# Multi-head masked cross-attention with output projection, residual and layer norm

A Trainium2 kernel in raw Bass, and a series of changes to it. Each change is traced through the code, then its result is given.

The kernel covers 16 sequences of 512 rows and 16 heads by one static schedule, `PLAN`, and every engine walks the same units y from `START` to `END`. The tensor engine computes scores twice, once into the two `ring` banks for the row maxima and once into `exp_banks` for the exponentials, and it also turns maxima and masks, sums probabilities and runs the projections in two halves through `proj_bank`. The vector engine drains `ring` and does the row statistics, the scalar engine seeds `exp_banks`, takes exponentials and evacuates projections, gpsimd splits low parts, adds probabilities and finishes output rows, and SP moves the data. Order between engines comes from counting semaphores only: each `ring` item has a number in `PLAN.ring`, and `ring_filled` and `ring_free` are compared with that number.

## The inputs

The reference program's inputs, by name, type and shape:

~~~text
x: float32 [16, 512, 512]
ctx_1024: float32 [16, 512, 512]
mask_BxSxS2_ik1: int32 [16, 512, 512]
L0_xattn_Wq: float32 [512, 512]
L0_xattn_bq: float32 [512]
L0_xattn_Wk: float32 [512, 512]
L0_xattn_bk: float32 [512]
L0_xattn_Wv: float32 [512, 512]
L0_xattn_bv: float32 [512]
L0_xattn_Wo: float32 [512, 512]
L0_xattn_bo: float32 [512]
L0_xattn_ln_g: float32 [512]
L0_xattn_ln_b: float32 [512]
~~~

## The kernel

This version passes the check below.

~~~python
from contextlib import ExitStack
import concourse.bass as bass
from concourse import mybir
FP32 = mybir.dt.float32
FP32R = mybir.dt.float32r
BF16 = mybir.dt.bfloat16
INT32 = mybir.dt.int32
ALU = mybir.AluOpType
ACT = mybir.ActivationFunctionType
NB = 16
L = 512
H = 512
P = 128
NH = 16
D = H // NH
HG = P // D
NG = NH // HG
NC = L // P
NK = H // P
EPS = 1e-5
SCALE = float(D) ** -0.5
MASKED = -float(2 ** 60)
LOWEST = -3.0e38
FULL = 16
UPS = NG * NC
UNITS = NB * UPS
GROUPS = NB * NG
LOOK = 6
START = -13
END = UNITS + 15
KS, QS, PS, CS = 4, 3, 4, 6
class Plan:
    SLOT = {2: ("K", 0, 3), 6: ("K", 1, 0), 10: ("K", 1, 1), 14: ("K", 1, 2),
            3: ("Q", 0, 3), 7: ("Q", 1, 0), 11: ("Q", 1, 1), 15: ("Q", 1, 2),
            12: ("V", 1, 0), 13: ("V", 1, 1), 0: ("V", 0, 2), 1: ("V", 0, 3),
            4: ("O", -1, 0), 5: ("O", -1, 1), 8: ("O", -1, 2), 9: ("O", -1, 3)}
    CASTS = {3: ((0, 0), (0, 1)), 4: ((0, 2), (0, 3)), 5: ((1, 0), (1, 1)), 6: ((1, 2), (1, 3))}
    def __init__(self):
        self.at, self.no, self.qk, self.v, self.o, self.unit = {}, {}, {}, {}, {}, {}
        self.qk_list = []
        for y in range(START, END):
            kind, seq, n = self.SLOT[y % UPS]
            seq += y // UPS
            if not 0 <= seq < NB:
                continue
            tile = (kind, seq, n)
            self.at[y], self.unit[tile] = tile, y
            self.no[tile] = len(self.no)
            if kind in "QK":
                self.qk[tile] = len(self.qk_list)
                self.qk_list.append(tile)
            else:
                kinds = self.v if kind == "V" else self.o
                kinds[tile] = len(kinds)
        self.ring = {}
        for y in range(START, END):
            for item in (self.score(y, 0), self.score(y, 1), self.score(y, 2), self.score(y, 3),
                         self.sums(y), self.mask(y), self.maxes(y)):
                if item:
                    self.ring[item] = len(self.ring)
    def score(self, y, h):
        a = y + LOOK
        return ("A", a // NC, a % NC, h) if 0 <= a < UNITS else None
    def sums(self, y):
        g, k = divmod(y - 4, NC)
        return ("S", g) if k == 0 and 0 <= g < GROUPS else None
    def maxes(self, y):
        g, k = divmod(y + 1, NC)
        return ("X", g) if k == 0 and 0 <= g < GROUPS else None
    def mask(self, y):
        s, kc = divmod(y + 3, UPS)
        return ("M", s, kc) if kc < NC and 0 <= s < NB else None
    def casts(self, y):
        seq = y // UPS + 1
        return [(seq, use, t) for use, t in self.CASTS.get(y % UPS, ())] if seq < NB else []
    def tile(self, y):
        return self.at.get(y)
    def before(self, tile):
        return self.at[max(y for y in self.at if y < self.unit[tile])]
PLAN = Plan()
def cast_no(seq, use, t):
    return 2 * NK * seq + use * NK + t
def xattn_program(nc, x, xT, cT, mask, WqT, WkT, WvT, WoT, bq, bk, bv, bo, ln_g, ln_b, out):
    w_scratch = nc.dram_tensor("w_scratch", (2 * NG, P, 2, NK, P), FP32, kind="Internal").ap()
    with ExitStack() as ctx:
        def sb(name, shape, dt=FP32):
            return ctx.enter_context(nc.sbuf_tensor(name, shape, dt))
        def banks(name, n):
            return ctx.enter_context(nc.psum_tensor(name, [P, n, L], FP32))
        wv_hi, wv_lo = sb("wv_hi", [P, NK, H], FP32R), sb("wv_lo", [P, NK, H], FP32R)
        w_tile = sb("w_tile", [P, 2, 2, NK, P], FP32R)
        wo = sb("wo", [P, NK, H])
        c_hi, c_lo = sb("c_hi", [P, NK, L], FP32R), sb("c_lo", [P, NK, L], FP32R)
        x_hi, x_lo = sb("x_hi", [P, NK, L], FP32R), sb("x_lo", [P, NK, L], FP32R)
        raw = sb("raw", [P, 6, L])
        q = sb("q", [P, QS, 2, L], FP32R)
        k = sb("k", [P, KS, 2, L], FP32R)
        max_rows = sb("max_rows", [P, 2, L], FP32R)
        max_wide = sb("max_wide", [P, NC, HG, D], FP32R)
        minus = sb("minus", [P, P], FP32R)
        v = sb("v", [P, 5, H])
        bias = sb("bias", [P, NC, L], BF16)
        biasT = sb("biasT", [P, NC, L], BF16)
        probs = sb("probs", [P, PS, HG, L])
        total = sb("total", [P, HG, L])
        ctxT = sb("ctxT", [P, CS, L])
        rows = sb("rows", [P, NC, L])
        bo_all = sb("bo_all", [P, H])
        g_all, b_all = sb("g_all", [P, H]), sb("b_all", [P, H])
        recipT = sb("recipT", [P, NK, P])
        ident = sb("ident", [P, P])
        ident_bf = sb("ident_bf", [P, P], BF16)
        ones = sb("ones", [P, D])
        bq_s, bk_s, bv_s = sb("bq_s", [P, NG]), sb("bk_s", [P, NG]), sb("bv_s", [P, NG])
        maxes = sb("maxes", [P, 2, HG * NC])
        recip = sb("recip", [P, L // D])
        stats = sb("stats", [P, 2, 6])
        moments = sb("moments", [P, 2, 2])
        rstd = sb("rstd", [P, 2])
        eps_t, half_t = sb("eps_t", [P, 1]), sb("half_t", [P, 1])
        exp_banks = banks("exp_banks", HG)
        ring = banks("ring", 2)
        ctx_bank = banks("ctx_bank", 1)
        proj_bank = banks("proj_bank", 1)
        def sem(name):
            return ctx.enter_context(nc.semaphore(name))
        wv_loaded, wk_loaded, wq_loaded, wo_loaded = (
            sem("wv_loaded"), sem("wk_loaded"), sem("wq_loaded"), sem("wo_loaded"))
        consts_loaded = sem("consts_loaded")
        consts_made = sem("consts_made")
        w_split = sem("w_split")
        bq_scaled = sem("bq_scaled")
        bv_wide = sem("bv_wide")
        bv_wo = sem("bv_wo")
        bo_ready = sem("bo_ready")
        wk_scratch, wq_scratch = sem("wk_scratch"), sem("wq_scratch")
        seeded = sem("seeded")
        scored = sem("scored")
        exps = sem("exps")
        ctx_mm = sem("ctx_mm")
        ring_filled = sem("ring_filled")
        ring_free = sem("ring_free")
        proj_done = sem("proj_done")
        hi_out, lo_out, v_out, o_out = sem("hi_out"), sem("lo_out"), sem("v_out"), sem("o_out")
        adds = sem("adds")
        sums_recip = sem("sums_recip")
        recip_wide = sem("recip_wide")
        normed = sem("normed")
        max_hi, max_lo = sem("max_hi"), sem("max_lo")
        w_loaded = [sem(f"w_loaded{n}") for n in range(2)]
        raw_loaded = [sem(f"raw_loaded{n}") for n in range(6)]
        rows_loaded = [sem(f"rows_loaded{n}") for n in range(NC)]
        rows_stored = [sem(f"rows_stored{n}") for n in range(NC)]
        hi_split, lo_split, bias_ready = sem("hi_split"), sem("lo_split"), sem("bias_ready")
        row_stats, row_moments = sem("row_stats"), sem("row_moments")
        rows_biased, eps_added, rstd_ready = sem("rows_biased"), sem("eps_added"), sem("rstd_ready")
        row_normed, row_scaled, row_done = sem("row_normed"), sem("row_scaled"), sem("row_done")
        def raw_no(seq, use, t):
            return 3 * NK * seq + use * NK + t
        def raw_wait(eng, seq, use, t):
            n = raw_no(seq, use, t)
            eng.wait_ge(raw_loaded[n % 6], FULL * (n // 6 + 1))
        block = ctx.enter_context(nc.Block())
        @block.sync
        def _(sp):
            for w, dst, done in ((WkT, probs[:, 0], wk_loaded), (WvT, probs[:, 2], wv_loaded),
                                 (WqT, probs[:, 1], wq_loaded), (WoT, wo[:, :, :], wo_loaded)):
                sp.dma_start(dst, w.rearrange("(t p) n -> p t n", p=P)).then_inc(done, FULL)
            for dst, src in ((bq_s, bq), (bk_s, bk), (bv_s, bv), (bo_all, bo), (g_all, ln_g),
                             (b_all, ln_b)):
                sp.dma_start(dst[:, :], src).then_inc(consts_loaded, FULL)
            def load_raw(seq, use, t):
                n = raw_no(seq, use, t)
                before = n - 6
                if before >= 0:
                    s, rest = divmod(before, 3 * NK)
                    if rest < 2 * NK:
                        sp.wait_ge(lo_split, cast_no(s, rest // NK, rest % NK) + 1)
                    else:
                        sp.wait_ge(bias_ready, s * NC + rest % NK + 1)
                dst = raw[:, n % 6] if use < 2 else raw[:, n % 6].bitcast(INT32)
                sp.dma_start(dst, (cT, xT, mask)[use][seq, t * P:(t + 1) * P, :]).then_inc(
                    raw_loaded[n % 6], FULL)
            def scratch(w, parts, count, done):
                sp.wait_ge(w_split, count)
                for n in range(NG):
                    for part in range(2):
                        sp.dma_start(w_scratch[w * NG + n, :, part],
                                     parts[part][:, :, n * P:(n + 1) * P].bitcast(FP32)).then_inc(
                            done, FULL)
            def load_weights(tile):
                i = PLAN.qk[tile]
                if i >= 2:
                    sp.wait_ge(proj_done, PLAN.no[PLAN.qk_list[i - 2]] + 1)
                else:
                    sp.wait_ge(wk_scratch if tile[0] == "K" else wq_scratch, 2 * NG * FULL)
                w = (0 if tile[0] == "K" else NG) + tile[2]
                sp.dma_start(w_tile[:, i % 2].bitcast(FP32), w_scratch[w]).then_inc(
                    w_loaded[i % 2], FULL)
            def load_row(tile):
                n = PLAN.o[tile]
                if n >= NC:
                    sp.wait_ge(rows_stored[n % NC], FULL * (n // NC))
                sp.dma_start(rows[:, n % NC], x[tile[1], tile[2] * P:(tile[2] + 1) * P, :]).then_inc(
                    rows_loaded[n % NC], FULL)
            def store_row(tile):
                n = PLAN.o[tile]
                sp.wait_ge(row_done, n + 1)
                sp.dma_start(out[tile[1], tile[2] * P:(tile[2] + 1) * P, :], rows[:, n % NC]
                             ).then_inc(rows_stored[n % NC], FULL)
            for t in range(NK):
                load_raw(0, 0, t)
            for t in range(2):
                load_raw(0, 1, t)
            scratch(0, (k[:, 0:2].rearrange("p a b n -> p (a b) n"),
                        k[:, 2:4].rearrange("p a b n -> p (a b) n")), 2, wk_scratch)
            scratch(1, (x_hi, x_lo), 5, wq_scratch)
            for y in range(START, END):
                for ahead, kinds in ((2, "QK"), (4, "O")):
                    tile = PLAN.tile(y + ahead)
                    if tile and tile[0] in kinds:
                        if kinds == "O":
                            load_row(tile)
                        else:
                            load_weights(tile)
                seq, at = y // UPS + 1, y % UPS
                if at == 4 and seq < NB:
                    load_raw(seq, 1, 2)
                    load_raw(seq, 1, 3)
                if at == 5 and seq < NB:
                    load_raw(seq, 2, 0)
                    load_raw(seq, 2, 1)
                if at == 6 and seq < NB:
                    load_raw(seq, 2, 2)
                    load_raw(seq, 2, 3)
                if at == 9 and seq + 1 < NB:
                    for t in range(NK):
                        load_raw(seq + 1, 0, t)
                if at == 11 and seq + 1 < NB:
                    for t in range(2):
                        load_raw(seq + 1, 1, t)
                tile = PLAN.tile(y - 5)
                if tile and tile[0] == "O":
                    store_row(tile)
            for n in range(NC):
                sp.wait_ge(rows_stored[n], FULL * NB)
        @block.gpsimd
        def _(pool):
            nc.gpsimd.memset(ident[:, :], 0.0).then_inc(consts_made, 1)
            nc.gpsimd.memset(eps_t[:, :], EPS).then_inc(consts_made, 1)
            nc.gpsimd.memset(half_t[:, :], -0.5).then_inc(consts_made, 1)
            nc.gpsimd.memset(ones[:, :], 1.0).then_inc(consts_made, 1)
            nc.gpsimd.memset(max_wide[:, :, :, :].bitcast(FP32), 0.0).then_inc(consts_made, 1)
            nc.gpsimd.memset(minus[:, :].bitcast(FP32), -1.0).then_inc(consts_made, 1)
            pool.wait_ge(consts_made, 6)
            nc.gpsimd.affine_select(out=ident[:, :], in_=ident[:, :], compare_op=ALU.not_equal,
                                    fill=1.0, base=0, pattern=[[-1, P]],
                                    channel_multiplier=1).then_inc(consts_made, 1)
            pool.wait_ge(consts_made, 7)
            nc.gpsimd.tensor_copy(ident_bf[:, :], ident[:, :]).then_inc(consts_made, 1)
            pool.wait_ge(bo_ready, 1)
            def split_lo(seq, use, t):
                n = cast_no(seq, use, t)
                hi, lo = ((c_hi, c_lo), (x_hi, x_lo))[use]
                pool.wait_ge(hi_split, n + 1)
                nc.gpsimd.tensor_tensor(lo[:, t], raw[:, raw_no(seq, use, t) % 6],
                                        hi[:, t].bitcast(FP32), ALU.subtract).then_inc(lo_split, 1)
            def add_probs(g, k):
                u = g * NC + k
                pool.wait_ge(exps, 2 * u + 2)
                if k == 1:
                    if g >= 1:
                        pool.wait_ge(ring_filled, PLAN.ring["S", g - 1] + 1)
                    first = probs[:, (u - 1) % PS]
                else:
                    pool.wait_ge(adds, 2 * g + 1)
                    first = total[:, :, :]
                nc.gpsimd.tensor_tensor(total[:, :, :], first, probs[:, u % PS],
                                        ALU.add).then_inc(adds, 1)
            def inverse_deviation(tile):
                n = PLAN.o[tile]
                at = slice(n % 2, n % 2 + 1)
                pool.wait_ge(row_moments, n + 1)
                if n >= 2:
                    pool.wait_ge(row_normed, n - 1)
                nc.gpsimd.tensor_tensor(rstd[:, at], moments[:, n % 2, 1:2], eps_t[:, :],
                                        ALU.add).then_inc(eps_added, 1)
                pool.wait_ge(eps_added, n + 1)
                nc.gpsimd.tensor_tensor(rstd[:, at], rstd[:, at], half_t[:, :],
                                        ALU.pow).then_inc(rstd_ready, 1)
            def scale_row(tile):
                n = PLAN.o[tile]
                pool.wait_ge(row_normed, n + 1)
                nc.gpsimd.tensor_tensor(rows[:, n % NC], rows[:, n % NC], g_all[:, :],
                                        ALU.mult).then_inc(row_scaled, 1)
                pool.wait_ge(row_scaled, n + 1)
                nc.gpsimd.tensor_tensor(rows[:, n % NC], rows[:, n % NC], b_all[:, :],
                                        ALU.add).then_inc(row_done, 1)
            for y in range(START, END):
                for cast in PLAN.casts(y - 1):
                    split_lo(*cast)
                tile = PLAN.tile(y)
                if tile and tile[0] == "O":
                    n = PLAN.o[tile]
                    pool.wait_ge(rows_loaded[n % NC], FULL * (n // NC + 1))
                    nc.gpsimd.tensor_tensor(rows[:, n % NC], rows[:, n % NC], bo_all[:, :],
                                            ALU.add).then_inc(rows_biased, 1)
                tile = PLAN.tile(y - 2)
                if tile and tile[0] == "O":
                    inverse_deviation(tile)
                tile = PLAN.tile(y - 4)
                if tile and tile[0] == "O":
                    scale_row(tile)
                g, k = divmod(y - 1, NC)
                if k in (1, 2) and 0 <= g < GROUPS:
                    add_probs(g, k)
        @block.scalar
        def _(act):
            def seed(u, wave):
                s, kc = u // UPS, u % NC
                if u % UPS < NC:
                    act.wait_ge(ring_free, PLAN.ring["M", s, kc] + 1)
                if u >= 1:
                    act.wait_ge(exps, 2 * u - 1 + wave)
                nc.scalar.copy(exp_banks[:, 2 - 2 * wave:4 - 2 * wave, :],
                               biasT[:, kc:kc + 1, :].to_broadcast([P, 2, L])).then_inc(seeded, 1)
            def exp(u, wave):
                act.wait_ge(scored, 2 * u + wave + 1)
                if u >= PS and wave == 0:
                    act.wait_ge(ctx_mm, u - PS + 1)
                    g, kc = divmod(u - PS, NC)
                    if kc == NC - 1:
                        act.wait_ge(ring_filled, PLAN.ring["S", g] + 1)
                    else:
                        act.wait_ge(adds, 2 * g + max(kc, 1))
                nc.scalar.activation(probs[:, u % PS, 2 - 2 * wave:4 - 2 * wave, :],
                                     exp_banks[:, 2 - 2 * wave:4 - 2 * wave, :],
                                     ACT.Exp).then_inc(exps, 1)
            def evacuate(tile):
                kind, seq, n = tile
                act.wait_ge(proj_done, PLAN.no[tile] + 1)
                if kind == "V":
                    m = seq * NC + n
                    if m >= 5:
                        s, kc = divmod(m - 5, NC)
                        act.wait_ge(ctx_mm, s * UPS + 3 * NC + kc + 1)
                    nc.scalar.copy(v[:, m % 5], proj_bank[:, 0]).then_inc(v_out, 1)
                else:
                    b_, to, slots = (bq_s, q, QS) if kind == "Q" else (bk_s, k, KS)
                    g = seq * NG + n
                    if g >= slots:
                        act.wait_ge(scored, 2 * NC * (g - slots + 1))
                    elif kind == "K":
                        act.wait_ge(wk_scratch, 2 * NG * FULL)
                    nc.scalar.activation(to[:, g % slots, 0], proj_bank[:, 0], ACT.Identity,
                                         bias=b_[:, n:n + 1]).then_inc(hi_out, 1)
            def cast(seq, use, t):
                raw_wait(act, seq, use, t)
                if seq:
                    act.wait_ge(proj_done, PLAN.no["KQ"[use], seq - 1, NG - 1] + 1)
                elif use == 1:
                    act.wait_ge(wq_scratch, 2 * NG * FULL)
                nc.scalar.copy((c_hi, x_hi)[use][:, t], raw[:, raw_no(seq, use, t) % 6]
                               ).then_inc(hi_split, 1)
            act.wait_ge(consts_loaded, 6 * FULL)
            act.wait_ge(bq_scaled, 1)
            act.wait_ge(bv_wo, 2)
            for y in range(START, END):
                for wave in range(2):
                    if 0 <= y < UNITS:
                        exp(y, wave)
                    if wave == 0:
                        tile = PLAN.tile(y - 1)
                        if tile and tile[0] != "O":
                            evacuate(tile)
                    if 0 <= y + 1 < UNITS:
                        seed(y + 1, wave)
                for c in PLAN.casts(y):
                    cast(*c)
        @block.vector
        def _(dve):
            def split(src, hi, lo, count):
                nc.vector.tensor_copy(hi, src).then_inc(w_split, 1)
                dve.wait_ge(w_split, count)
                nc.vector.tensor_tensor(lo, src, hi.bitcast(FP32), ALU.subtract).then_inc(w_split, 1)
            dve.wait_ge(wk_loaded, FULL)
            split(probs[:, 0], k[:, 0:2].rearrange("p a b n -> p (a b) n"),
                  k[:, 2:4].rearrange("p a b n -> p (a b) n"), 1)
            dve.wait_ge(wq_loaded, FULL)
            nc.vector.tensor_scalar(probs[:, 1], probs[:, 1], SCALE, None,
                                    ALU.mult).then_inc(w_split, 1)
            dve.wait_ge(w_split, 3)
            split(probs[:, 1], x_hi[:, :, :], x_lo[:, :, :], 4)
            dve.wait_ge(wv_loaded, FULL)
            split(probs[:, 2], wv_hi[:, :, :], wv_lo[:, :, :], 6)
            dve.wait_ge(consts_loaded, 6 * FULL)
            nc.vector.tensor_scalar(bq_s[:, :], bq_s[:, :], SCALE, None,
                                    ALU.mult).then_inc(bq_scaled, 1)
            nc.vector.tensor_copy(recipT[:, :, :], bv_s[:, :].unsqueeze(2).to_broadcast([P, NG, P])
                                  ).then_inc(bv_wide, 1)
            dve.wait_ge(bv_wo, 1)
            nc.vector.tensor_tensor(bo_all[:, :], proj_bank[:, 0], bo_all[:, :],
                                    ALU.add).then_inc(bo_ready, 1)
            dve.wait_ge(consts_made, 8)
            def row_max(y, h):
                item = PLAN.score(y, h)
                if not item:
                    return
                _, g, c, _ = item
                n = PLAN.ring[item]
                dve.wait_ge(ring_filled, n + 1)
                if g % NG == 0:
                    dve.wait_ge(bias_ready, g // NG * NC + c + 1)
                at = c * HG + h
                nc.vector.tensor_tensor_reduce(
                    out=ring[:, n % 2], in0=ring[:, n % 2], in1=bias[:, c], scale=1.0,
                    scalar=LOWEST, op0=ALU.add, op1=ALU.max,
                    accum_out=maxes[:, g % 2, at:at + 1]).then_inc(ring_free, 1)
            def split_max(g):
                dve.wait_ge(ring_free, PLAN.ring["A", g, NC - 1, HG - 1] + 1)
                if g >= 1:
                    dve.wait_ge(ring_filled, PLAN.ring["X", g - 1] + 1)
                row_maxes = maxes[:, g % 2].rearrange("p (c h) -> p c h", c=NC)
                nc.vector.tensor_copy(max_wide[:, :, :, 0], row_maxes).then_inc(max_hi, 1)
                dve.wait_ge(max_hi, g + 1)
                nc.vector.tensor_tensor(max_wide[:, :, :, 1], row_maxes,
                                        max_wide[:, :, :, 0].bitcast(FP32),
                                        ALU.subtract).then_inc(max_lo, 1)
            def copy_max(g):
                n = PLAN.ring["X", g]
                dve.wait_ge(ring_filled, n + 1)
                if g >= 2:
                    dve.wait_ge(scored, 2 * NC * (g - 1))
                nc.vector.tensor_copy(max_rows[:, g % 2], ring[:, n % 2]).then_inc(ring_free, 1)
            def finish_tile(tile):
                kind, seq, n = tile
                if kind == "O":
                    m = PLAN.o[tile]
                    dve.wait_ge(proj_done, PLAN.no[tile] + 1)
                    dve.wait_ge(rows_biased, m + 1)
                    nc.vector.tensor_tensor(rows[:, m % NC], proj_bank[:, 0], rows[:, m % NC],
                                            ALU.add).then_inc(o_out, 1)
                elif kind != "V":
                    b_, to, slots = (bq_s, q, QS) if kind == "Q" else (bk_s, k, KS)
                    at = (seq * NG + n) % slots
                    dve.wait_ge(hi_out, PLAN.qk[tile] + 1)
                    nc.vector.scalar_tensor_tensor(
                        out=to[:, at, 1], in0=proj_bank[:, 0], scalar=b_[:, n:n + 1],
                        in1=to[:, at, 0].bitcast(FP32), op0=ALU.add,
                        op1=ALU.subtract).then_inc(lo_out, 1)
            def turn_sums(g):
                n = PLAN.ring["S", g]
                dve.wait_ge(ring_filled, n + 1)
                if g >= 1:
                    dve.wait_ge(normed, g)
                nc.vector.transpose(recipT[:, :, :].rearrange("p a q -> p (a q)"),
                                    ring[:, n % 2]).then_inc(ring_free, 1)
            def invert_sums(g):
                dve.wait_ge(ring_free, PLAN.ring["S", g] + 1)
                nc.vector.reciprocal(recip[:, :], recipT[:, :, :].rearrange(
                    "p a (b i) -> p (a b) i", i=D)[:, :, 0]).then_inc(sums_recip, 1)
            def widen_recip(g):
                dve.wait_ge(sums_recip, g + 1)
                nc.vector.transpose(
                    recipT[:, :, :].rearrange("p a (b i) -> p (a b) i", i=D),
                    recip[:, :].unsqueeze(2).to_broadcast([P, L // D, D])).then_inc(recip_wide, 1)
            def normalise_ctx(g):
                dve.wait_ge(recip_wide, g + 1)
                if g >= CS:
                    dve.wait_ge(proj_done, PLAN.no["O", (g - CS) // NG, NC - 1] + 1)
                nc.vector.tensor_tensor(ctxT[:, g % CS], ctx_bank[:, 0],
                                        recipT[:, :, :].rearrange("p a q -> p (a q)"),
                                        ALU.mult).then_inc(normed, 1)
            def copy_mask(s, kc):
                n = PLAN.ring["M", s, kc]
                dve.wait_ge(ring_filled, n + 1)
                if s >= 1:
                    dve.wait_ge(seeded, 2 * (s * UPS - NC + kc) + 2)
                nc.vector.tensor_copy(biasT[:, kc], ring[:, n % 2]).then_inc(ring_free, 1)
            def convert_mask(s, c):
                raw_wait(dve, s, 2, c)
                if s >= 1:
                    dve.wait_ge(ring_free, PLAN.ring["A", s * NG - 1, c, HG - 1] + 1)
                    dve.wait_ge(ring_filled, PLAN.ring["M", s - 1, NC - 1] + 1)
                nc.vector.tensor_scalar(bias[:, c], raw[:, raw_no(s, 2, c) % 6].bitcast(INT32),
                                        0.0, MASKED, ALU.is_equal, ALU.mult).then_inc(bias_ready, 1)
            def row_statistics(tile):
                n = PLAN.o[tile]
                dve.wait_ge(o_out, n + 1)
                if n >= 2:
                    dve.wait_ge(row_moments, n - 1)
                nc.vector.bn_stats(stats[:, n % 2], rows[:, n % NC]).then_inc(row_stats, 1)
            def row_aggregate(tile):
                n = PLAN.o[tile]
                dve.wait_ge(row_stats, n + 1)
                if n >= 2:
                    dve.wait_ge(row_normed, n - 1)
                nc.vector.bn_aggr(moments[:, n % 2], stats[:, n % 2]).then_inc(row_moments, 1)
            def normalise_row(tile):
                n = PLAN.o[tile]
                dve.wait_ge(rstd_ready, n + 1)
                dve.wait_ge(row_moments, n + 1)
                nc.vector.tensor_scalar(rows[:, n % NC], rows[:, n % NC], moments[:, n % 2, 0:1],
                                        rstd[:, n % 2:n % 2 + 1], ALU.subtract,
                                        ALU.mult).then_inc(row_normed, 1)
            for y in range(START, END):
                g, at = divmod(y - 5, NC)
                summed = g if at == 0 and 0 <= g < GROUPS else None
                row_max(y, 0)
                if summed is not None:
                    widen_recip(summed)
                row_max(y, 1)
                if summed is not None:
                    normalise_ctx(summed)
                g, at = divmod(y + 2, NC)
                if at == 0 and 0 <= g < GROUPS:
                    split_max(g)
                tile = PLAN.tile(y - 1)
                if tile:
                    finish_tile(tile)
                row_max(y, 2)
                row_max(y, 3)
                if PLAN.sums(y):
                    turn_sums(PLAN.sums(y)[1])
                    invert_sums(PLAN.sums(y)[1])
                if PLAN.mask(y):
                    copy_mask(*PLAN.mask(y)[1:])
                if PLAN.maxes(y):
                    copy_max(PLAN.maxes(y)[1])
                if tile and tile[0] == "O":
                    row_statistics(tile)
                tile = PLAN.tile(y - 2)
                if tile and tile[0] == "O":
                    row_aggregate(tile)
                tile = PLAN.tile(y - 3)
                if tile and tile[0] == "O":
                    normalise_row(tile)
                s, c = divmod(y + 9, UPS)
                if c < NC and 0 <= s < NB:
                    convert_mask(s, c)
        @block.tensor
        def _(pe):
            pe.wait_ge(wo_loaded, FULL)
            pe.wait_ge(bv_wide, 1)
            for t in range(NK):
                mm = nc.tensor.matmul(proj_bank[:, 0], recipT[:, t], wo[:, t], start=t == 0,
                                      stop=t == NK - 1)
            mm.then_inc(bv_wo, 1)
            for b in range(HG):
                mm = nc.tensor.matmul(exp_banks[:, b], wo[:, 0, 0:P], wo[:, 0], start=True, stop=True)
            mm.then_inc(bv_wo, 1)
            pe.wait_ge(bo_ready, 1)
            pe.wait_ge(consts_made, 8)
            pe.wait_ge(w_split, 7)
            def scores(y, wave):
                item = PLAN.score(y, 2 * wave)
                if item:
                    _, g, c, _ = item
                    n = PLAN.ring[item]
                    if n >= 1:
                        pe.wait_ge(ring_free, n)
                    if c == 0 and wave == 0:
                        pe.wait_ge(lo_out, PLAN.qk["Q", g // NG, g % NG] + 1)
                if 0 <= y < UNITS:
                    gb, kc = divmod(y, NC)
                    if kc == 0 and wave == 0:
                        pe.wait_ge(ring_free, PLAN.ring["X", gb] + 1)
                        if gb % NG == 0:
                            pe.wait_ge(lo_out, PLAN.qk["Q", gb // NG, gb % NG] + 1)
                    pe.wait_ge(seeded, 2 * y + wave + 1)
                for part, (a, b) in enumerate(((0, 0), (1, 0), (0, 1), (None, None))):
                    for h in (2 * wave, 2 * wave + 1):
                        if item and part < 3:
                            rows_h = slice(h * D, (h + 1) * D)
                            mm = nc.tensor.matmul(
                                ring[:, (n + h % 2) % 2],
                                q[rows_h, g % QS, a, c * P:(c + 1) * P],
                                k[rows_h, g % KS, b, :], start=part == 0, stop=part == 2)
                    if item and part == 2:
                        mm.then_inc(ring_filled, 2)
                    if not 0 <= y < UNITS:
                        continue
                    for h in (2 - 2 * wave, 3 - 2 * wave):
                        rows_h = slice(h * D, (h + 1) * D)
                        if part < 3:
                            nc.tensor.matmul(
                                exp_banks[:, h], k[rows_h, gb % KS, b, kc * P:(kc + 1) * P],
                                q[rows_h, gb % QS, a, :], start=False, stop=False,
                                skip_group_check=True)
                        else:
                            two = slice(h * D, h * D + 2)
                            mm = nc.tensor.matmul(
                                exp_banks[:, h], minus[two, :], max_rows[two, gb % 2, :],
                                start=False, stop=True, skip_group_check=True)
                    if part == 3:
                        mm.then_inc(scored, 1)
            def context(u):
                g, kc = divmod(u, NC)
                m = g // NG * NC + kc
                pe.wait_ge(exps, 2 * u + 2)
                if kc == 0 and g >= 1:
                    pe.wait_ge(normed, g)
                if g % NG == 0:
                    pe.wait_ge(v_out, m + 1)
                for h in range(HG):
                    col = (g % NG * HG + h) * D
                    mm = nc.tensor.matmul(ctx_bank[h * D:(h + 1) * D, 0], v[:, m % 5, col:col + D],
                                          probs[:, u % PS, h], start=kc == 0, stop=kc == NC - 1)
                mm.then_inc(ctx_mm, 1)
            def sum_probs(g):
                n = PLAN.ring["S", g]
                pe.wait_ge(adds, 2 * g + 2)
                pe.wait_ge(ring_free, n - 1)
                for part, of in enumerate((total, probs[:, (g * NC + 3) % PS])):
                    for h in range(HG):
                        mm = nc.tensor.matmul(ring[h * D:(h + 1) * D, n % 2], ones[:, :], of[:, h],
                                              start=part == 0, stop=part == 1)
                mm.then_inc(ring_filled, 1)
            def turn_maxes(g):
                n = PLAN.ring["X", g]
                pe.wait_ge(max_lo, g + 1)
                pe.wait_ge(ring_free, n - 1)
                for c in range(NC):
                    mm = nc.tensor.transpose(ring[:, n % 2, c * P:(c + 1) * P],
                                             max_wide[:, c].rearrange("p h d -> p (h d)")
                                             .bitcast(FP32), ident[:, :])
                mm.then_inc(ring_filled, 1)
            def turn_mask(s, kc):
                n = PLAN.ring["M", s, kc]
                pe.wait_ge(bias_ready, (s + 1) * NC)
                pe.wait_ge(ring_free, n - 1)
                for c in range(NC):
                    mm = nc.tensor.matmul(ring[:, n % 2, c * P:(c + 1) * P],
                                          bias[:, c, kc * P:(kc + 1) * P], ident_bf[:, :],
                                          start=True, stop=True)
                mm.then_inc(ring_filled, 1)
            def projection(tile, half):
                kind, seq, n = tile
                cols = slice(n * P, (n + 1) * P)
                if half == 0:
                    if PLAN.no[tile]:
                        b = PLAN.before(tile)
                        if b[0] in "QK":
                            pe.wait_ge(lo_out, PLAN.qk[b] + 1)
                        else:
                            pe.wait_ge(v_out if b[0] == "V" else o_out,
                                       (PLAN.v if b[0] == "V" else PLAN.o)[b] + 1)
                    if kind in "QK":
                        i = PLAN.qk[tile]
                        pe.wait_ge(w_loaded[i % 2], FULL * (i // 2 + 1))
                    if kind == "O":
                        pe.wait_ge(normed, (seq + 1) * NG)
                    elif n == 0:
                        pe.wait_ge(lo_split, cast_no(seq, kind == "Q", NK - 1) + 1)
                parts = []
                for t in range(NK):
                    if kind == "O":
                        parts.append((ctxT[:, (seq * NG + t) % CS, cols], wo[:, t]))
                    elif kind == "V":
                        parts += [(c_hi[:, t, cols], wv_hi[:, t]), (c_lo[:, t, cols], wv_hi[:, t]),
                                  (c_hi[:, t, cols], wv_lo[:, t])]
                    else:
                        hi, lo = (x_hi, x_lo) if kind == "Q" else (c_hi, c_lo)
                        wh, wl = w_tile[:, i_of(tile), 0, t], w_tile[:, i_of(tile), 1, t]
                        parts += [(wh, hi[:, t]), (wl, hi[:, t]), (wh, lo[:, t])]
                middle = len(parts) // 2
                for m in range(*((0, middle) if half == 0 else (middle, len(parts)))):
                    a, b = parts[m]
                    mm = nc.tensor.matmul(proj_bank[:, 0], a, b, start=m == 0,
                                          stop=m == len(parts) - 1)
                if half:
                    mm.then_inc(proj_done, 1)
            def i_of(tile):
                return PLAN.qk[tile] % 2
            for y in range(START, END):
                scores(y, 0)
                if PLAN.tile(y - 1):
                    projection(PLAN.tile(y - 1), 1)
                scores(y, 1)
                if 0 <= y - 1 < UNITS:
                    context(y - 1)
                if PLAN.sums(y):
                    sum_probs(PLAN.sums(y)[1])
                if PLAN.tile(y):
                    projection(PLAN.tile(y), 0)
                if PLAN.mask(y):
                    turn_mask(*PLAN.mask(y)[1:])
                if PLAN.maxes(y):
                    turn_maxes(PLAN.maxes(y)[1])
def kernel(x, ctx_1024, mask_BxSxS2_ik1, L0_xattn_Wq, L0_xattn_bq, L0_xattn_Wk, L0_xattn_bk,
           L0_xattn_Wv, L0_xattn_bv, L0_xattn_Wo, L0_xattn_bo, L0_xattn_ln_g, L0_xattn_ln_b):
    import numpy as np
    import concourse.bacc as bacc
    from concourse.bass_utils import run_bass_kernel_spmd
    def a(t):
        return np.asarray(t)
    def columns(t):
        return np.ascontiguousarray(a(t).reshape(NG, P).T)
    def everywhere(t):
        return np.ascontiguousarray(np.broadcast_to(a(t), (P, H)))
    ins = {
        "x_dram": np.ascontiguousarray(a(x)),
        "xT_dram": np.ascontiguousarray(a(x).transpose(0, 2, 1)),
        "cT_dram": np.ascontiguousarray(a(ctx_1024).transpose(0, 2, 1)),
        "mask_dram": np.ascontiguousarray(a(mask_BxSxS2_ik1)),
        "WqT_dram": np.ascontiguousarray(a(L0_xattn_Wq).T),
        "WkT_dram": np.ascontiguousarray(a(L0_xattn_Wk).T),
        "WvT_dram": np.ascontiguousarray(a(L0_xattn_Wv).T),
        "WoT_dram": np.ascontiguousarray(a(L0_xattn_Wo).T),
        "bq_dram": columns(L0_xattn_bq),
        "bk_dram": columns(L0_xattn_bk),
        "bv_dram": columns(L0_xattn_bv),
        "bo_dram": everywhere(L0_xattn_bo),
        "ln_g_dram": everywhere(L0_xattn_ln_g),
        "ln_b_dram": everywhere(L0_xattn_ln_b),
    }
    nc = bacc.Bacc("TRN2", target_bir_lowering=False, num_devices=1)
    aps = [nc.dram_tensor(n, t.shape, mybir.dt.from_np(t.dtype), kind="ExternalInput").ap()
           for n, t in ins.items()]
    aps.append(nc.dram_tensor("out_dram", (NB, L, H), FP32, kind="ExternalOutput").ap())
    xattn_program(nc, *aps)
    r = run_bass_kernel_spmd(nc, [ins], core_ids=[0])
    return r.results[0]["out_dram"]
~~~

## The check

Each version is built for the chip and then run in the instruction-level simulator with its race detector on. The run must end, and the outputs must be finite and agree with the reference within bounds. A version can fail by a data race (a PSUM bank conflict among them), a semaphore race, a deadlock, NaN or inf, wrong values, a read of memory that it has not written, or a refusal by the build. The simulator fills memory that was never written with NaN and refuses most reads of bytes that still belong to an earlier tile.

## Change 1, to the kernel above

~~~diff
--- before.py
+++ after.py
@@ -532,7 +532,7 @@
                 tile = PLAN.tile(y - 2)
                 if tile and tile[0] == "O":
                     row_aggregate(tile)
-                tile = PLAN.tile(y - 3)
+                tile = PLAN.tile(y - 4)
                 if tile and tile[0] == "O":
                     normalise_row(tile)
                 s, c = divmod(y + 9, UPS)
@@ -663,7 +663,7 @@
                         hi, lo = (x_hi, x_lo) if kind == "Q" else (c_hi, c_lo)
                         wh, wl = w_tile[:, i_of(tile), 0, t], w_tile[:, i_of(tile), 1, t]
                         parts += [(wh, hi[:, t]), (wl, hi[:, t]), (wh, lo[:, t])]
-                middle = len(parts) // 2
+                middle = len(parts) // 3
                 for m in range(*((0, middle) if half == 0 else (middle, len(parts)))):
                     a, b = parts[m]
                     mm = nc.tensor.matmul(proj_bank[:, 0], a, b, start=m == 0,
~~~

The change runs `normalise_row` one unit later on the vector engine and moves the split point of each `projection` from half of its matmuls to a third. Two things are to be checked: whether every wait on `row_normed` can still be met in each engine's program order before `END`, and whether the matmuls moved to the second half stay within one accumulation in `proj_bank`.

The last output tile sits at unit 265, since slot 9 of `SLOT` carries sequence 15 at y = 256 + 9. `normalise_row` now reaches it at 269, gpsimd's `scale_row` waits for it in its own unit 269, SP stores at 270, and `END` is 271. Output units run 20, 21, 24, 25, 36, 37, so tile n comes at least four units after tile n - 2. `row_aggregate` and `inverse_deviation` run two units after their tile, which is six or more after tile n - 2, while that tile is normalised four after. `normalise_row` needs `rstd_ready` from two units after the tile. No `row_normed` wait points forward.

`parts` holds 12 entries for K, Q and V and 4 for O, so `middle` becomes 4 and 1. Half 0 still issues m = 0 with `start=m == 0`; half 1 issues the rest and alone raises `proj_done`. Between the halves the tensor engine writes `ring` and `exp_banks`, all other banks. The operand waits stand in half 0, ahead of both halves, and buffers are released by `proj_done`. One accumulation remains.

Verdict: it passes the check.

Result: the version passed the check.

## Change 2, on top of change 1

~~~diff
--- before.py
+++ after.py
@@ -27,14 +27,14 @@
 GROUPS = NB * NG
 LOOK = 6
 START = -13
-END = UNITS + 15
+END = UNITS + 17
 KS, QS, PS, CS = 4, 3, 4, 6
 class Plan:
     SLOT = {2: ("K", 0, 3), 6: ("K", 1, 0), 10: ("K", 1, 1), 14: ("K", 1, 2),
             3: ("Q", 0, 3), 7: ("Q", 1, 0), 11: ("Q", 1, 1), 15: ("Q", 1, 2),
             12: ("V", 1, 0), 13: ("V", 1, 1), 0: ("V", 0, 2), 1: ("V", 0, 3),
             4: ("O", -1, 0), 5: ("O", -1, 1), 8: ("O", -1, 2), 9: ("O", -1, 3)}
-    CASTS = {3: ((0, 0), (0, 1)), 4: ((0, 2), (0, 3)), 5: ((1, 0), (1, 1)), 6: ((1, 2), (1, 3))}
+    CASTS = {3: ((0, 0), (0, 1)), 4: ((0, 2), (0, 3), (1, 0)), 5: ((1, 1), (1, 2)), 6: ((1, 3),)}
     def __init__(self):
         self.at, self.no, self.qk, self.v, self.o, self.unit = {}, {}, {}, {}, {}, {}
         self.qk_list = []
@@ -55,7 +55,7 @@
         self.ring = {}
         for y in range(START, END):
             for item in (self.score(y, 0), self.score(y, 1), self.score(y, 2), self.score(y, 3),
-                         self.sums(y), self.mask(y), self.maxes(y)):
+                         self.mask(y), self.maxes(y), self.sums(y)):
                 if item:
                     self.ring[item] = len(self.ring)
     def score(self, y, h):
@@ -239,7 +239,7 @@
                 if at == 11 and seq + 1 < NB:
                     for t in range(2):
                         load_raw(seq + 1, 1, t)
-                tile = PLAN.tile(y - 5)
+                tile = PLAN.tile(y - 6)
                 if tile and tile[0] == "O":
                     store_row(tile)
             for n in range(NC):
@@ -299,21 +299,21 @@
             for y in range(START, END):
                 for cast in PLAN.casts(y - 1):
                     split_lo(*cast)
+                g, k = divmod(y - 1, NC)
+                if k in (1, 2) and 0 <= g < GROUPS:
+                    add_probs(g, k)
                 tile = PLAN.tile(y)
                 if tile and tile[0] == "O":
                     n = PLAN.o[tile]
                     pool.wait_ge(rows_loaded[n % NC], FULL * (n // NC + 1))
                     nc.gpsimd.tensor_tensor(rows[:, n % NC], rows[:, n % NC], bo_all[:, :],
                                             ALU.add).then_inc(rows_biased, 1)
-                tile = PLAN.tile(y - 2)
+                tile = PLAN.tile(y - 3)
                 if tile and tile[0] == "O":
                     inverse_deviation(tile)
-                tile = PLAN.tile(y - 4)
+                tile = PLAN.tile(y - 5)
                 if tile and tile[0] == "O":
                     scale_row(tile)
-                g, k = divmod(y - 1, NC)
-                if k in (1, 2) and 0 <= g < GROUPS:
-                    add_probs(g, k)
         @block.scalar
         def _(act):
             def seed(u, wave):
@@ -401,7 +401,7 @@
             dve.wait_ge(bv_wo, 1)
             nc.vector.tensor_tensor(bo_all[:, :], proj_bank[:, 0], bo_all[:, :],
                                     ALU.add).then_inc(bo_ready, 1)
-            dve.wait_ge(consts_made, 8)
+            dve.wait_ge(consts_made, 6)
             def row_max(y, h):
                 item = PLAN.score(y, h)
                 if not item:
@@ -499,7 +499,6 @@
             def normalise_row(tile):
                 n = PLAN.o[tile]
                 dve.wait_ge(rstd_ready, n + 1)
-                dve.wait_ge(row_moments, n + 1)
                 nc.vector.tensor_scalar(rows[:, n % NC], rows[:, n % NC], moments[:, n % 2, 0:1],
                                         rstd[:, n % 2:n % 2 + 1], ALU.subtract,
                                         ALU.mult).then_inc(row_normed, 1)
@@ -507,10 +506,9 @@
                 g, at = divmod(y - 5, NC)
                 summed = g if at == 0 and 0 <= g < GROUPS else None
                 row_max(y, 0)
+                row_max(y, 1)
                 if summed is not None:
                     widen_recip(summed)
-                row_max(y, 1)
-                if summed is not None:
                     normalise_ctx(summed)
                 g, at = divmod(y + 2, NC)
                 if at == 0 and 0 <= g < GROUPS:
@@ -520,13 +518,13 @@
                     finish_tile(tile)
                 row_max(y, 2)
                 row_max(y, 3)
-                if PLAN.sums(y):
-                    turn_sums(PLAN.sums(y)[1])
-                    invert_sums(PLAN.sums(y)[1])
                 if PLAN.mask(y):
                     copy_mask(*PLAN.mask(y)[1:])
                 if PLAN.maxes(y):
                     copy_max(PLAN.maxes(y)[1])
+                if PLAN.sums(y):
+                    turn_sums(PLAN.sums(y)[1])
+                    invert_sums(PLAN.sums(y)[1])
                 if tile and tile[0] == "O":
                     row_statistics(tile)
                 tile = PLAN.tile(y - 2)
@@ -550,7 +548,7 @@
                 mm = nc.tensor.matmul(exp_banks[:, b], wo[:, 0, 0:P], wo[:, 0], start=True, stop=True)
             mm.then_inc(bv_wo, 1)
             pe.wait_ge(bo_ready, 1)
-            pe.wait_ge(consts_made, 8)
+            pe.wait_ge(consts_made, 6)
             pe.wait_ge(w_split, 7)
             def scores(y, wave):
                 item = PLAN.score(y, 2 * wave)
@@ -679,14 +677,14 @@
                 scores(y, 1)
                 if 0 <= y - 1 < UNITS:
                     context(y - 1)
+                if PLAN.mask(y):
+                    turn_mask(*PLAN.mask(y)[1:])
+                if PLAN.maxes(y):
+                    turn_maxes(PLAN.maxes(y)[1])
                 if PLAN.sums(y):
                     sum_probs(PLAN.sums(y)[1])
                 if PLAN.tile(y):
                     projection(PLAN.tile(y), 0)
-                if PLAN.mask(y):
-                    turn_mask(*PLAN.mask(y)[1:])
-                if PLAN.maxes(y):
-                    turn_maxes(PLAN.maxes(y)[1])
 def kernel(x, ctx_1024, mask_BxSxS2_ik1, L0_xattn_Wq, L0_xattn_bq, L0_xattn_Wk, L0_xattn_bk,
            L0_xattn_Wv, L0_xattn_bv, L0_xattn_Wo, L0_xattn_bo, L0_xattn_ln_g, L0_xattn_ln_b):
     import numpy as np
~~~

The change moves sums after masks and maxes in the `ring` order, reorders gpsimd work, shifts row stages and `CASTS`, extends `END`, lowers two `consts_made` waits to 6 and drops a `row_moments` wait. Two things are to be checked: whether `ident` and `ident_bf` are complete before the tensor engine reads them, and whether `PLAN.ring` numbers match the order of fills and `ring_free` increments.

Gpsimd issues six memsets, `affine_select` behind a wait for 6, the `ident_bf` copy behind a wait for 7, and only then any `split_lo`. A count of 6 therefore covers just the memsets. The tensor engine first reads `ident_bf` in `turn_mask` at y = -3 and `ident` in `turn_maxes` at y = -1. At y = -10 its first `projection` has waited for `lo_split` of 4. Each Pool core takes its instructions in turn and an instruction completes when all eight have finished (the Trainium skill, "GPSIMD Engine Reference"), so that count follows both writes.

Sums fall on y divisible by 4, maxes one unit before, so of these two the sums meet only a mask, at multiples of 16. At y = 16 the mask is item 107 and the sums 108. The tensor engine now issues `turn_mask` before `sum_probs`, and the vector engine `copy_mask` before `turn_sums`, raising `ring_free` to 108, then 109, which `invert_sums` awaits.

`rstd_ready` follows gpsimd's own `row_moments` wait. The moved casts keep their numbers and all their waits. The last tile, unit 265, is scaled at 270 and stored at 271, inside `END` of 273.

Verdict: it passes the check.

Result: the version passed the check.

## Change 3, on top of change 2

~~~diff
--- before.py
+++ after.py
@@ -401,7 +401,7 @@
             dve.wait_ge(bv_wo, 1)
             nc.vector.tensor_tensor(bo_all[:, :], proj_bank[:, 0], bo_all[:, :],
                                     ALU.add).then_inc(bo_ready, 1)
-            dve.wait_ge(consts_made, 6)
+            dve.wait_ge(consts_made, 8)
             def row_max(y, h):
                 item = PLAN.score(y, h)
                 if not item:
@@ -548,7 +548,7 @@
                 mm = nc.tensor.matmul(exp_banks[:, b], wo[:, 0, 0:P], wo[:, 0], start=True, stop=True)
             mm.then_inc(bv_wo, 1)
             pe.wait_ge(bo_ready, 1)
-            pe.wait_ge(consts_made, 6)
+            pe.wait_ge(consts_made, 8)
             pe.wait_ge(w_split, 7)
             def scores(y, wave):
                 item = PLAN.score(y, 2 * wave)
~~~

The change raises the `consts_made` waits of the vector and tensor engines from 6 to 8. Two things are to be checked: whether `consts_made` reaches 8 without gpsimd first needing anything those engines do after the wait, and whether the count of 8 covers `ident`, `ident_bf`, `max_wide` and `minus` before their first use.

Gpsimd opens its program with six memsets that each add one to `consts_made`, waits for 6, runs `affine_select` for the seventh, waits for 7, and runs the copy to `ident_bf` for the eighth. Its first wait on another engine, `pool.wait_ge(bo_ready, 1)`, stands after that copy. The vector engine raises `bo_ready` ahead of its own `consts_made` wait, and the `bv_wo` matmuls it needs stand ahead of the tensor engine's wait. The count thus reaches 8 from gpsimd alone, and no circle can form.

Exactly eight instructions increment `consts_made`, so 8 is its final value and means that each of them has completed, in whatever order. After its memset `max_wide` is first written by `split_max` at y = -2 and read by `turn_maxes` at y = -1, where `ident` is read too. `ident_bf` is first read by `turn_mask` at y = -3, and `minus` in the last part of `scores` at y = 0. All of these lie in the loops, behind the raised waits, so these four are complete before either engine first uses them.

Verdict: it passes the check.

Result: the version passed the check.

## Change 4, to the kernel above

~~~diff
--- before.py
+++ after.py
@@ -34,7 +34,7 @@
             3: ("Q", 0, 3), 7: ("Q", 1, 0), 11: ("Q", 1, 1), 15: ("Q", 1, 2),
             12: ("V", 1, 0), 13: ("V", 1, 1), 0: ("V", 0, 2), 1: ("V", 0, 3),
             4: ("O", -1, 0), 5: ("O", -1, 1), 8: ("O", -1, 2), 9: ("O", -1, 3)}
-    CASTS = {3: ((0, 0), (0, 1)), 4: ((0, 2), (0, 3)), 5: ((1, 0), (1, 1)), 6: ((1, 2), (1, 3))}
+    CASTS = {3: ((0, 0), (0, 1)), 4: ((0, 2), (0, 3), (1, 0)), 5: ((1, 1), (1, 2)), 6: ((1, 3),)}
     def __init__(self):
         self.at, self.no, self.qk, self.v, self.o, self.unit = {}, {}, {}, {}, {}, {}
         self.qk_list = []
@@ -55,7 +55,7 @@
         self.ring = {}
         for y in range(START, END):
             for item in (self.score(y, 0), self.score(y, 1), self.score(y, 2), self.score(y, 3),
-                         self.sums(y), self.mask(y), self.maxes(y)):
+                         self.mask(y), self.maxes(y), self.sums(y)):
                 if item:
                     self.ring[item] = len(self.ring)
     def score(self, y, h):
~~~

The change moves one cast of `x_hi` a unit earlier and another from the last unit to the one before in `CASTS`, and numbers sums after masks and maxes in `PLAN.ring`. Two things are to be checked: whether the `PLAN.ring` numbers agree with the issue order of `sum_probs`, `turn_mask`, `invert_sums` and `copy_mask`, and whether each moved cast finds its slice of `x_hi` free.

Sums and a mask share a unit when y is a multiple of 16, first at y = 16. Ahead of its last two items stand 92 scores, 7 masks, 5 maxes and 3 sums, so mask 3 of sequence 1 is now item 107 and the sums of group 3 item 108. The issue order is untouched: `sum_probs` precedes `turn_mask`, and `turn_sums` with `invert_sums` precedes `copy_mask`.

With items 0 to 106 freed, `sum_probs` passes its wait for 107 and `turn_mask` its wait for 106, so `ring_filled` reaches 109. `turn_sums` accepts that and raises `ring_free` from 107 to 108. `invert_sums` then waits for 108 + 1 = 109. The missing increment belongs to `copy_mask`, which stands behind `invert_sums` on the same engine.

The casts are clear: every cast to `x_hi` past sequence 0 waits for `proj_done` of the previous sequence's last Q tile, whose second half is issued in slot 4, and SP loads slice 2, now cast in slot 5, in slot 4.

At y = 17 `scores` also waits for `ring_free` of 109, so `scored`, `exps` and `proj_done` stop and the remaining engines park behind them.

Verdict: it deadlocks.

Result: the version deadlocked.

~~~text
DeadlockException: Deadlock detected!
simulate(): machine quiescent with 6 timeline(s) still parked — deadlock:
  Core 0: DVE waits for an instruction of its own.
  Core 0: DVE is stuck at I-6331 (Reciprocal, kernel.py:460): ring_free (Sem118) is 108 and must be >= 109. DVE I-6334 (TensorCopy, kernel.py:479) would add 1, but comes 2 instructions after this wait, on the same engine; 1107 more instructions would add to it.
  Core 0: SP is stuck at I-169 (DMACopy, kernel.py:198): proj_done (Sem119) is 20 and must be >= 23. PE I-12048 (Matmult, kernel.py:669) would add 1, but comes 20 instructions after I-12028, where PE is stuck; 235 more instructions would add to it.
[cut]
~~~

## Change 5, to the kernel above

~~~diff
--- before.py
+++ after.py
@@ -527,6 +527,9 @@
                     copy_mask(*PLAN.mask(y)[1:])
                 if PLAN.maxes(y):
                     copy_max(PLAN.maxes(y)[1])
+                if PLAN.sums(y):
+                    turn_sums(PLAN.sums(y)[1])
+                    invert_sums(PLAN.sums(y)[1])
                 if tile and tile[0] == "O":
                     row_statistics(tile)
                 tile = PLAN.tile(y - 2)
~~~

The change adds calls of `turn_sums` and `invert_sums` after `copy_max` in the vector engine's loop, beside the calls before `copy_mask`. Two things are to be checked: whether `ring_free` rises by exactly one for each item of `PLAN.ring`, and whether every read of `ring` by `turn_sums` is ordered against the tensor engine's next write of that bank.

`turn_sums` ends in `.then_inc(ring_free, 1)`, and at a unit with sums it is now called twice for one item. The first case is y = 4: 44 scores, 4 masks and 2 maxes precede it, so the sums of group 0 are item 50 and `ring_free` goes to 51 and then 52. At y = 5 the second pair of scores, item 53, waits for 53, which is reached before `row_max` has drained item 52. The count is broken.

Item 50 lies in bank 0. The first call's 51 already lets `scores` at y = 5 write both banks, while the second call still reads bank 0, and nothing orders the two.

An earlier hazard needs no progress of the tensor engine. At y = 4 there is no mask and no max, so the second `turn_sums` directly follows the reciprocal of `invert_sums`, which reads `recipT`. It rewrites `recipT`, but waits only for `ring_filled` of 51, already met, and g = 0 skips `normed`. Nothing waits for `sums_recip` in between, and the drain between vector instructions is only a start gap (the Trainium skill, "VectorE: DVE Perf Modes"). The write of `recipT` races with that read.

Verdict: it fails with a data race.

Result: the version failed with a data race.

~~~text
RaceCondition: Single-core race (core 0)
WRITE(recipT) without proper synchronization with prior op READ(recipT) which is DVE instruction #122, but this WRITE is only synchronized with DVE instructions through #121.
Prior Instruction I-6131 : DVE Reciprocal wait:S[ring_free]>=51 out=[dt.float32@recip_set:[[16, 128], [1, 16]]] in=[dt.float32@recipT_set:[[512, 128], [32, 16]]]  update:S[sums_recip]++1
Current Instruction I-6133 : DVE StreamTranspose wait:S[ring_filled]>=51 out=[dt.float32@recipT_set:[[512, 128], [1, 512]]] in=[dt.float32@ring_set:[[1024, 128], [1, 512]]]  update:S[ring_free]++1
~~~

## Change 6, on top of change 2

~~~diff
--- before.py
+++ after.py
@@ -252,7 +252,7 @@
             nc.gpsimd.memset(ones[:, :], 1.0).then_inc(consts_made, 1)
             nc.gpsimd.memset(max_wide[:, :, :, :].bitcast(FP32), 0.0).then_inc(consts_made, 1)
             nc.gpsimd.memset(minus[:, :].bitcast(FP32), -1.0).then_inc(consts_made, 1)
-            pool.wait_ge(consts_made, 6)
+            pool.wait_ge(consts_made, 4)
             nc.gpsimd.affine_select(out=ident[:, :], in_=ident[:, :], compare_op=ALU.not_equal,
                                     fill=1.0, base=0, pattern=[[-1, P]],
                                     channel_multiplier=1).then_inc(consts_made, 1)
@@ -401,7 +401,7 @@
             dve.wait_ge(bv_wo, 1)
             nc.vector.tensor_tensor(bo_all[:, :], proj_bank[:, 0], bo_all[:, :],
                                     ALU.add).then_inc(bo_ready, 1)
-            dve.wait_ge(consts_made, 6)
+            dve.wait_ge(consts_made, 8)
             def row_max(y, h):
                 item = PLAN.score(y, h)
                 if not item:
@@ -548,7 +548,7 @@
                 mm = nc.tensor.matmul(exp_banks[:, b], wo[:, 0, 0:P], wo[:, 0], start=True, stop=True)
             mm.then_inc(bv_wo, 1)
             pe.wait_ge(bo_ready, 1)
-            pe.wait_ge(consts_made, 6)
+            pe.wait_ge(consts_made, 8)
             pe.wait_ge(w_split, 7)
             def scores(y, wave):
                 item = PLAN.score(y, 2 * wave)
~~~

The change lowers gpsimd's `consts_made` wait before `affine_select` from 6 to 4 and raises the vector and tensor engines' waits from 6 to 8. Two things are to be checked: whether a count of 4 guarantees that the memset of `ident` has finished when `affine_select` reads it, and whether counts of 7 and 8 still stand for `affine_select` and the copy to `ident_bf`.

The memset of `ident` is the first of six on gpsimd, followed by those of `eps_t`, `half_t`, `ones`, `max_wide` and `minus`, each adding one to `consts_made`. Each Pool core begins an instruction only after its share of the one before, and an instruction completes when all eight cores are done (the Trainium skill, "GPSIMD Engine Reference"). The increments therefore arrive in program order, and a count of 4 means that the first four memsets have landed. `affine_select` touches only `ident`, so the memsets of `max_wide` and `minus`, which may still be running, do not concern it.

Before the wait for 7 only the six memsets and `affine_select` have been issued, and the copy to `ident_bf` stands behind that wait. Reaching 7 takes all seven, so `ident` is finished when the copy reads it. The copy alone supplies the eighth count.

The vector and tensor engines now wait for 8, the full total, which also covers `max_wide` and `minus`. Gpsimd reaches `pool.wait_ge(bo_ready, 1)` only after the copy, so neither wait can close a circle.

Verdict: it passes the check.

Result: the version passed the check.
